# A change to a kernel

A Trainium2 kernel in Tile for eight cores. Each change is traced through the code before it is run; then its result is given, and at the end why.

## The inputs

From the reference program:

~~~python
kernel_name = 'mk_macaron_d1_jaxref_r4_98a085'
_drawn_inputs = setup_float32
def setup_float32(seed: int=0):
    np.random.seed(seed)
    _w = jnp.asarray
    def _L0_attn_setup():
        import jax, jax.numpy as jnp
        import numpy as np
        B, T = (4, 512)
        D_MODEL = 256
        N_HEADS = 8
        HEAD_DIM = 64
        KV_LRANK = 64
        def _orthogonalize_per_head(w):
            chunks = w.reshape(N_HEADS, HEAD_DIM, D_MODEL)
            def ns(m):
                A = m @ m.T
                Bm = 1.5 * jnp.eye(HEAD_DIM, dtype=m.dtype) - 0.5 * A
                return Bm @ m
            return jax.vmap(ns)(chunks).reshape(w.shape)
        key = jax.random.key(0)
        ks = jax.random.split(key, 6)
        def lin(k, out_dim, in_dim):
            bound = 1.0 / np.sqrt(in_dim)
            return jax.random.uniform(k, (out_dim, in_dim), jnp.float32, -bound, bound)
        Wq = _orthogonalize_per_head(lin(ks[0], N_HEADS * HEAD_DIM, D_MODEL))
        return {'x': jax.random.normal(ks[1], (B, T, D_MODEL), jnp.float32), 'Wq': Wq, 'Wkv_down': lin(ks[2], KV_LRANK, D_MODEL), 'Wk_up': lin(ks[3], N_HEADS * HEAD_DIM, KV_LRANK), 'Wv_up': lin(ks[4], N_HEADS * HEAD_DIM, KV_LRANK), 'Wo': lin(ks[5], D_MODEL, N_HEADS * HEAD_DIM)}
    _L0_attn_in = _L0_attn_setup()
    def _L0_ffn_setup():
        import jax, jax.numpy as jnp
        import numpy as np
        B, S, H, I, E = (2, 1024, 256, 128, 8)
        key = jax.random.key(0)
        ks = jax.random.split(key, 5)
        scale_h = 1.0 / np.sqrt(H)
        scale_i = 1.0 / np.sqrt(I)
        return {'hidden_states': jax.random.normal(ks[0], (B, S, H), dtype=jnp.float32), 'gate_w': jax.random.normal(ks[1], (E, H), dtype=jnp.float32) * scale_h, 'w_gate': jax.random.normal(ks[2], (E, I, H), dtype=jnp.float32) * scale_h, 'w_up': jax.random.normal(ks[3], (E, I, H), dtype=jnp.float32) * scale_h, 'w_down': jax.random.normal(ks[4], (E, H, I), dtype=jnp.float32) * scale_i}
    _L0_ffn_in = _L0_ffn_setup()
    _d = {'L0_attn_x': _L0_attn_in['x'], 'L0_attn_Wq': _L0_attn_in['Wq'], 'L0_attn_Wkv_down': _L0_attn_in['Wkv_down'], 'L0_attn_Wk_up': _L0_attn_in['Wk_up'], 'L0_attn_Wv_up': _L0_attn_in['Wv_up'], 'L0_attn_Wo': _L0_attn_in['Wo'], 'L0_ffn_gate_w': _L0_ffn_in['gate_w'], 'L0_ffn_w_gate': _L0_ffn_in['w_gate'], 'L0_ffn_w_up': _L0_ffn_in['w_up'], 'L0_ffn_w_down': _L0_ffn_in['w_down']}
    _x0 = _d['L0_attn_x']
    _d['L0_attn_x'] = jax.random.normal(jax.random.fold_in(jax.random.key(0), 1), (4, 1024, 256), dtype=_x0.dtype)
    del _x0
    return _d
def setup_float32(seed=0):
    import zlib
    import numpy as np
    out = dict(_drawn_inputs(seed))
    spreads = {}
    factors = {'L0_attn_Wq': 3.989,
     'L0_attn_Wkv_down': 4.05,
     'L0_attn_Wk_up': 3.821,
     'L0_attn_Wv_up': 3.5,
     'L0_attn_Wo': 3.448}
    for name, (base, spread) in spreads.items():
        noise = np.random.default_rng([zlib.crc32(name.encode()), seed]).standard_normal(out[name].shape)
        drawn = base * np.exp(spread * noise) if base else spread * noise
        out[name] = jnp.asarray(drawn.astype(out[name].dtype))
    for name, factor in factors.items():
        out[name] = (out[name] * factor).astype(out[name].dtype)
    return out
def setup_inputs():
    return {k: jnp.asarray(v).astype(jnp.bfloat16) for k, v in setup_float32(0).items()}
~~~

## The kernel

This version passes the check below.

~~~python
import contextlib
import concourse.bass as bass
import concourse.tile as tile
from concourse import mybir
from concourse.libnrt import PhysicalAddress, get_dma_mask_from_physical, logical_to_physical_core_id
from concourse.masks import make_identity
F32 = mybir.dt.float32
BF = mybir.dt.bfloat16
HF = mybir.dt.float16
ALU = mybir.AluOpType
ACT = mybir.ActivationFunctionType
AX = mybir.AxisListType
ENG = mybir.EngineType
T = 4
D = 256
E = 8
SHIFT = 60.0
def _core(arm, rank):
    logical = arm.logical - arm.logical % 8 + rank
    phys = logical_to_physical_core_id(logical, arm.node_id_4)
    pa = PhysicalAddress.from_phys(phys, node_id=arm.node_id_4)
    return pa, get_dma_mask_from_physical(arm.pa.phys, phys)
def kernel(tc, ins, outs):
    nc = tc.nc
    v, s, g, pe = nc.vector, nc.scalar, nc.gpsimd, nc.tensor
    out = outs[0]
    x_d = ins["L0_attn_x"][:, :, :].flatten_outer_dims()
    with contextlib.ExitStack() as st:
        const = st.enter_context(tc.tile_pool(name="const", bufs=1))
        work = st.enter_context(tc.tile_pool(name="work", bufs=2))
        ps = st.enter_context(tc.tile_pool(name="ps", bufs=2, space=bass.MemoryType.PSUM))
        def bank(tag, name, shape, dt=F32):
            return ps.tile(list(shape), dt, name=name, tag=tag, bufs={"S": 3, "gut": 2}.get(tag, 1))
        x_sb = const.tile([128, T, D], BF, name="x_sb")
        x_v = x_d.rearrange("(p t) d -> p t d", t=T)
        wg_sb = const.tile([128, E, D], BF, name="wg_sb")
        wu_sb = const.tile([128, E, D], BF, name="wu_sb")
        gw_sb = const.tile([8, D], BF, name="gw_sb")
        wg_v = ins["L0_ffn_w_gate"][:, :, :].rearrange("e i d -> i e d")
        wu_v = ins["L0_ffn_w_up"][:, :, :].rearrange("e i d -> i e d")
        nc.sync.dma_start(out=x_sb[:, 0:2], in_=x_v[:, 0:2])
        nc.scalar.dma_start(out=x_sb[:, 2:4], in_=x_v[:, 2:4])
        nc.sync.dma_start(out=gw_sb[:], in_=ins["L0_ffn_gate_w"][:, :])
        nc.scalar.dma_start(out=wu_sb[:, 0:4], in_=wu_v[:, 0:4])
        nc.sync.dma_start(out=wg_sb[:, 0:4], in_=wg_v[:, 0:4])
        nc.scalar.dma_start(out=wu_sb[:, 4:8], in_=wu_v[:, 4:8])
        nc.sync.dma_start(out=wg_sb[:, 4:8], in_=wg_v[:, 4:8])
        wd_sb = const.tile([128, E, 2, 128], BF, name="wd_sb")
        nc.sync.dma_start(out=wd_sb[:], in_=ins["L0_ffn_w_down"][:, :, :].rearrange("e (h a) i -> h e a i", a=2))
        wkv_sb = const.tile([64, D], BF, name="wkv_sb")
        nc.sync.dma_start(out=wkv_sb[:], in_=ins["L0_attn_Wkv_down"][:, :])
        wq_sb = const.tile([128, 4, D], BF, name="wq_sb")
        nc.sync.dma_start(out=wq_sb[:], in_=ins["L0_attn_Wq"][:, :].rearrange("(j o) d -> o j d", o=128))
        warm = const.tile([128, 512], HF, name="warm")
        v.memset(warm[:], 1.0)
        idh = const.tile([128, 128], HF, name="idh")
        idb = const.tile([128, 128], BF, name="idb")
        make_identity(nc, idh[:])
        make_identity(nc, idb[:])
        mhalf = const.tile([128, T], F32, name="mhalf")
        g.memset(mhalf[:], -0.5)
        em8 = const.tile([128, E], F32, name="em8")
        g.iota(em8[:], pattern=[[1, E]], base=-E, channel_multiplier=0, allow_small_or_imprecise_dtypes=True)
        ones_h = warm[:, 0:128]
        bias_c = const.tile([128, 1], F32, name="bias_c")
        g.memset(bias_c[:], -SHIFT)
        wk_bd = const.tile([128, 4, 128], BF, name="wk_bd")
        wv_bd = const.tile([128, 4, 128], BF, name="wv_bd")
        g.memset(wk_bd[:], 0.0)
        g.memset(wv_bd[:], 0.0)
        for w_bd, nm in ((wk_bd, "L0_attn_Wk_up"), (wv_bd, "L0_attn_Wv_up")):
            src = ins[nm][:, :].rearrange("(j two o) r -> two o j r", two=2, o=64)
            for a in range(2):
                nc.sync.dma_start(out=w_bd[a * 64:(a + 1) * 64, :, a * 64:(a + 1) * 64], in_=src[a])
        wo_sb = const.tile([128, 2, 512], BF, name="wo_sb")
        nc.sync.dma_start(out=wo_sb[:], in_=ins["L0_attn_Wo"][:, :].rearrange("(a m) o -> m a o", a=2))
        CW = 256 + 2 * 66
        mine = const.tile([128, 2, CW], HF, name="mine")
        peer = const.tile([128, 2, CW], HF, name="peer")
        def latT(kv, kt):
            return kv[:, kt // 2, (kt % 2) * 128:(kt % 2 + 1) * 128]
        def ltok(kv, kt):
            o = 256 + (kt % 2) * 66
            return kv[:, kt // 2, o:o + 65]
        def ltoks(c):
            return mine[:, c, 256:].rearrange("p (t r) -> p t r", t=2)
        for c in range(2):
            g.memset(ltoks(c)[:, :, 64:66], 1.0)
        gath = const.tile([128, 8, T, D], BF, name="gath")
        osb = const.tile([128, T, D], BF, name="osb")
        cctx = tc.collective(replica_groups=[list(range(8))], shared_outs=[peer[:], gath[:]], sems=5)
        cc = st.enter_context(cctx)
        s.preload_act_table(ACT.Silu)
        pw = bank("S", "pw", [128, 512])
        for _ in range(9):
            pe.matmul(pw[:], lhsT=ones_h, rhs=warm[:], start=True, stop=True)
        def layernorm(src, n, nm, tag="misc", ev=None):
            stats = work.tile([128, n, 6], F32, name="stats" + nm)
            mv = work.tile([128, n, 2], F32, name="mv" + nm)
            vpe = work.tile([128, n], F32, name="vpe" + nm)
            rstd = work.tile([128, n], F32, name="rstd" + nm)
            xn = work.tile([128, n, D], HF, name="xn" + nm)
            for t in range(n):
                v.bn_stats(stats[:, t, :], src(t))
            for t in range(n):
                v.bn_aggr(mv[:, t, :], stats[:, t, :])
            v.tensor_scalar_add(vpe[:], mv[:, :, 1], 1e-5)
            g.tensor_tensor(out=rstd[:], in0=vpe[:], in1=mhalf[:, :n], op=ALU.pow)
            for t in range(n):
                v.tensor_scalar(out=xn[:, t, :], in0=src(t), scalar1=mv[:, t, 0:1], scalar2=rstd[:, t:t + 1],
                                op0=ALU.subtract, op1=ALU.mult)
            pt = bank(tag, "pt_x", [128, 2, n, 128], HF)
            for t in range(n):
                for c in range(2):
                    last = pe.transpose(pt[:, c, t, :], xn[:, t, c * 128:(c + 1) * 128], idh[:])
            xnT = work.tile([128, 2, n, 128], HF, name="xnT" + nm)
            (ev or v.tensor_copy)(xnT[:], pt[:])
            return xn, xnT, last
        def route(xn, xnT, n, nm, tag="misc", out=None):
            pl = bank(tag, "pl", [128, n, E])
            for t in range(n):
                for c in range(2):
                    pe.matmul(pl[:, t, :], lhsT=xnT[:, c, t, :], rhs=gwT[:, c, :], start=(c == 0), stop=(c == 1))
            mx = work.tile([128, n], F32, name="mx" + nm)
            v.tensor_reduce(out=mx[:], in_=pl[:], axis=AX.X, op=ALU.max)
            th = work.tile([128, n], F32, name="th" + nm)
            with tc.high_priority():
                s.activation(th[:], mx[:], ACT.Tanh, scale=0.5)
            eq = work.tile([128, n, E], F32, name="eq" + nm)
            v.tensor_tensor(out=eq[:], in0=pl[:], in1=mx[:].unsqueeze(2).to_broadcast([128, n, E]), op=ALU.is_equal)
            v.tensor_tensor(out=eq[:], in0=eq[:], in1=em8[:].unsqueeze(1).to_broadcast([128, n, E]), op=ALU.mult)
            rw = work.tile([128, n], F32, name="rw" + nm)
            v.tensor_scalar(out=rw[:], in0=th[:], scalar1=0.5, scalar2=0.5, op0=ALU.mult, op1=ALU.add)
            drw = work.tile([128, n, 128], HF, name="drw" + nm)
            for t in range(n):
                v.tensor_scalar_mul(drw[:, t, :], idh[:], rw[:, t:t + 1])
            px = bank(tag, "px", [128, 2, n, 128])
            for c in range(2):
                for t in range(n):
                    pe.matmul(px[:, c, t, :], lhsT=xn[:, t, c * 128:(c + 1) * 128], rhs=drw[:, t, :], start=True, stop=True)
            xsT = out[0] if out else work.tile([128, 2, n * 128], HF, name="xsT" + nm)
            v.tensor_copy(xsT if out else xsT[:], px[:].rearrange("p c t q -> p c (t q)"))
            sel = work.tile([128, n], F32, name="sel" + nm)
            v.tensor_reduce(out=sel[:], in_=eq[:], axis=AX.X, op=ALU.min)
            dsel = work.tile([128, n, 128], HF, name="dsel" + nm)
            for t in range(n):
                v.tensor_scalar_mul(dsel[:, t, :], idh[:], sel[:, t:t + 1])
            psel = bank(tag, "psel", [128, n * 128])
            pe.matmul(psel[:], lhsT=ones_h, rhs=dsel[:].rearrange("p t q -> p (t q)"), start=True, stop=True)
            selb = out[1] if out else work.tile([128, n * 128], BF, name="selb" + nm)
            with tc.high_priority():
                s.copy(selb if out else selb[:], psel[:])
            return xsT, selb
        def gate_up(pg, pu, e, xsT):
            for w, p in ((wgT, pg), (wuT, pu)):
                for c in range(2):
                    pe.matmul(p, lhsT=w[:, c, e, :], rhs=xsT[:, c, :], start=(c == 0), stop=(c == 1))
        class Experts:
            def __init__(self, xsT, selb, n, m, nm, tag, mul, silu=False, ytag="py"):
                self.xsT, self.selb, self.n, self.m, self.nm, self.tag, self.mul, self.silu = xsT, selb, n, m, nm, tag, mul, silu
                self.steps, self.ytag = E // m, ytag
                self.h = {}
            def act(self, i):
                n, m, q, nm = self.n, self.m, self.n * 128, self.nm
                gu = bank(self.tag, "gu", [128, 2, m * q])
                for k in range(m):
                    gate_up(gu[:, 0, k * q:(k + 1) * q], gu[:, 1, k * q:(k + 1) * q], i * m + k, self.xsT)
                th = work.tile([128, m * q], BF, name="th" + nm)
                with tc.high_priority():
                    self.last = s.activation(th[:], gu[:, 0, :], ACT.Silu if self.silu else ACT.Tanh,
                                             scale=1.0 if self.silu else 0.5)
                um = work.tile([128, m, q], BF, name="um" + nm)
                for k in range(m):
                    v.scalar_tensor_tensor(out=um[:, k, :], in0=self.selb, scalar=float(i * m + k - E),
                                           in1=gu[:, 1, k * q:(k + 1) * q], op0=ALU.is_equal, op1=ALU.mult)
                ga = th
                if not self.silu:
                    ga = work.tile([128, m * q], BF, name="ga" + nm)
                    v.scalar_tensor_tensor(out=ga[:], in0=th[:], scalar=1.0, in1=gu[:, 0, :], op0=ALU.add, op1=ALU.mult)
                self.h[i] = h = work.tile([128, m * q], BF, name="h" + nm, bufs=4)
                eng = self.mul[i] if isinstance(self.mul, (list, tuple)) else self.mul
                eng.tensor_tensor(out=h[:], in0=um[:].rearrange("p i q -> p (i q)"), in1=ga[:], op=ALU.mult)
            def down(self, i):
                n, m, q = self.n, self.m, self.n * 128
                if i == 0:
                    self.py = bank(self.ytag, "py", [128, n, D])
                for k in range(m):
                    for t in range(n):
                        pe.matmul(self.py[:, t, :], lhsT=self.h[i][:, k * q + t * 128:k * q + (t + 1) * 128],
                                  rhs=wdT[:, i * m + k].rearrange("p a m -> p (a m)"),
                                  start=(i == 0 and k == 0 and t == 0), stop=(i == self.steps - 1 and k == m - 1),
                                  skip_group_check=True)
            def run(self, lo=0, hi=None):
                for i in range(lo, self.steps if hi is None else hi):
                    self.act(i)
                    if i:
                        self.down(i - 1)
                if hi is None:
                    self.down(self.steps - 1)
        def ffn_out(py, dst, src, n, k=0.25):
            for t in range(n):
                v.scalar_tensor_tensor(out=dst(t).rearrange("p (m a) -> p a m", a=2),
                                       in0=py[:, t, :].rearrange("p (a m) -> p a m", a=2), scalar=k,
                                       in1=src(t).rearrange("p (m a) -> p a m", a=2), op0=ALU.mult, op1=ALU.add)
        def tiles(buf, t0):
            return lambda t: buf[:, t0 + t, :]
        gwT = const.tile([128, 2, E], BF, name="gwT")
        pt = bank("gut", "pt_gw", [128, 2, E], BF)
        for c in range(2):
            pe.transpose(pt[:, c, :], gw_sb[:, c * 128:(c + 1) * 128], idb[:8, :8])
        s.copy(gwT[:], pt[:])
        wgT = const.tile([128, 2, E, 128], BF, name="wgT")
        wuT = const.tile([128, 2, E, 128], BF, name="wuT")
        wdT = const.tile([128, E, 2, 128], BF, name="wdT")
        def gu_weights(half):
            for dst, srct in ((wuT, wu_sb), (wgT, wg_sb)):
                pt = bank("S", "pt_w", [128, 2, 4, 128], BF)
                for e in range(4):
                    for c in range(2):
                        pe.transpose(pt[:, c, e, :], srct[:, 4 * half + e, c * 128:(c + 1) * 128], idb[:])
                for c in range(2):
                    s.copy(dst[:, c, 4 * half:4 * half + 4, :], pt[:, c])
        def d_weights(half):
            pt = bank("pc", "pt_wd", [128, 4, 2, 128], BF)
            for e in range(4):
                for a in range(2):
                    pe.transpose(pt[:, e, a, :], wd_sb[:, half * 4 + e, a, :], idb[:])
            (s.copy, v.tensor_copy)[half](wdT[:, half * 4:half * 4 + 4], pt[:])
        r1 = []
        xn, xnT, last_t = layernorm(tiles(x_sb, 0), 2, "a")
        r1.append(route(xn, xnT, 2, "a"))
        with tc.issue_after(last_t.ins):
            gu_weights(0)
        xn, xnT, _ = layernorm(tiles(x_sb, 2), 2, "a", "gut")
        r1.append(route(xn, xnT, 2, "a", "gut"))
        with tc.issue_after(last_t.ins):
            gu_weights(1)
            d_weights(0)
            d_weights(1)
        x1 = const.tile([128, T, D], F32, name="x1")
        qbd = const.tile([128, T, 4, 2, 128], HF, name="qbd")
        def project(c):
            ev = (s.copy, v.tensor_copy)[c]
            hn, hT, _ = layernorm(tiles(x1, 2 * c), 2, "a", "misc", ev)
            hTf = hT[:].rearrange("p c t q -> p c (t q)")
            pk = bank("gut", "pk", [128, 256])
            for cc2 in range(2):
                pe.matmul(pk[:], lhsT=wkvT[:, cc2].rearrange("p a r -> p (a r)"), rhs=hTf[:, cc2, :],
                          start=(cc2 == 0), stop=(cc2 == 1))
            ev(mine[:, c, 0:256], pk[:])
            pkt = bank("gut", "pkt", [128, 2, 64])
            for t in range(2):
                for cc2 in range(2):
                    pe.matmul(pkt[:, t, :], lhsT=hT[:, cc2, t, :], rhs=wkvT[:, cc2, 0, :], start=(cc2 == 0), stop=(cc2 == 1))
            ev(ltoks(c)[:, :, 0:64], pkt[:])
            for jj in range(2):
                pq = bank("gut", "pq", [128, 2, 2, 128])
                for i in range(2):
                    for cc2 in range(2):
                        pe.matmul(pq[:, i].rearrange("p t q -> p (t q)"), lhsT=m_sb[:, cc2, 2 * jj + i, :], rhs=hTf[:, cc2, :],
                                  start=(cc2 == 0), stop=(cc2 == 1))
                for a in range(2):
                    (s.copy, v.tensor_copy)[a](
                        qbd[a * 64:(a + 1) * 64, 2 * c:2 * c + 2, 2 * jj:2 * jj + 2, a, :].rearrange("p t i q -> p i t q"),
                        pq[a * 64:(a + 1) * 64])
        for a in range(2):
            v.memset(qbd[(1 - a) * 64:(2 - a) * 64, :, :, a, :], 0.0)
        wkvT = const.tile([128, 2, 2, 64], HF, name="wkvT")
        m_sb = const.tile([128, 2, 4, 128], HF, name="m_sb")
        fa = Experts(r1[0][0], r1[0][1][:], 2, 1, "e1", "S", v, True)
        fb = Experts(r1[1][0], r1[1][1][:], 2, 1, "e1", "S", (v, v, g, g, v, v, v, v), True)
        fa.run()
        ffn_out(fa.py, tiles(x1, 0), tiles(x_sb, 0), 2, 0.5)
        pt = bank("gut", "pt_kv", [128, 2, 64], BF)
        for c in range(2):
            pe.transpose(pt[:, c, :], wkv_sb[:, c * 128:(c + 1) * 128], idb[:64, :64])
        for a in range(2):
            s.copy(wkvT[:, :, a, :], pt[:])
        for c in range(2):
            pm = bank("gut", "pm", [128, 4, 128])
            for j in range(4):
                pe.matmul(pm[:, j, :], lhsT=wq_sb[:, j, c * 128:(c + 1) * 128], rhs=wk_bd[:, j, :], start=True, stop=True)
            s.mul(m_sb[:, c], pm[:], 0.125)
        project(0)
        fb.run(0, 6)
        def send(i, c):
            for arm in tc.SwitchCoreId([ENG.Pool]):
                pa, mask = _core(arm, (arm.logical % 8) ^ 1)
                cc.remote_dma(peer[:, c], mine[:, c], remote_sem=cc.sems[i], pid=pa.pnc, routing_id=pa.rid,
                              dma_engine_mask=mask)
        ctxn = const.tile([128, T, 4, 128], HF, name="ctxn")
        recs = const.tile([128, T, 2, 2, 2], F32, name="recs")
        x2 = const.tile([128, T, D], F32, name="x2")
        class Group:
            def __init__(self, t, kv, combos):
                self.t, self.kv, self.combos = t, kv, combos
                sc = bank("S", "sc", [128, 2, 256])
                for i, (j, kt) in enumerate(combos):
                    pe.matmul(sc[:, i, :], lhsT=latT(kv, kt), rhs=qbd[:, t, j].rearrange("p a q -> p (a q)"),
                              start=True, stop=True)
                self.p = work.tile([128, 2, 2, 128], BF, name="p_sb", bufs=24)
                self.exp = s.activation(self.p[:].rearrange("p i a q -> p i (a q)"), sc[:], ACT.Exp, bias=-SHIFT)
        def reduce(t, jp, groups):
            pc = bank("pc", "pc", [128, 2, 2, 65])
            for n, gr in enumerate(groups):
                for i, (j, kt) in enumerate(gr.combos):
                    for a in range(2):
                        pe.matmul(pc[:, j % 2, a, :], lhsT=gr.p[:, i, a, :], rhs=ltok(gr.kv, kt),
                                  start=(n == 0 and i == 0 and a == 0), stop=(n == len(groups) - 1), skip_group_check=True)
            rec = recs[:, t, jp]
            v.reciprocal(rec, pc[:, :, :, 64])
            v.tensor_tensor(out=ctxn[:, t, 2 * jp:2 * jp + 2, :].rearrange("p j (a r) -> p j a r", a=2),
                            in0=pc[:, :, :, 0:64], in1=rec.unsqueeze(3).to_broadcast([128, 2, 2, 64]), op=ALU.mult)
        def quarter(t, kv, jp, c):
            return [Group(t, kv, [(j, 2 * c), (j, 2 * c + 1)]) for j in (2 * jp, 2 * jp + 1)]
        send(0, 0)
        fb.run(6)
        with tc.issue_after(fb.last.ins):
            s.preload_act_table(ACT.Exp)
        ffn_out(fb.py, tiles(x1, 2), tiles(x_sb, 2), 2, 0.5)
        project(1)
        cc.wait_inc(cc.sems[0], 16, acquire=[peer[:, 0]])
        early = {}
        for kv in (mine, peer):
            for t in range(2):
                for jp in range(2):
                    early.setdefault((t, jp), []).extend(quarter(t, kv, jp, 0))
        send(1, 1)
        cc.wait_inc(cc.sems[1], 16, acquire=[peer[:, 1]])
        woT = const.tile([128, 4, 256], BF, name="woT")
        pt = bank("gut", "pt_wo", [128, 4, 256], BF)
        for j in range(4):
            for a in range(2):
                pe.transpose(pt[:, j, a * 128:(a + 1) * 128], wo_sb[:, a, j * 128:(j + 1) * 128], idb[:])
        v.tensor_copy(woT[:], pt[:])
        w2 = const.tile([128, 4, 256], HF, name="w2")
        for k in range(2):
            pm = bank("gut", "pw2", [128, 2, 256])
            for jj in range(2):
                j = 2 * k + jj
                pe.matmul(pm[:, jj, :], lhsT=wv_bd[:, j, :], rhs=woT[:, j, :], start=True, stop=True)
            v.tensor_copy(w2[:, 2 * k:2 * k + 2], pm[:])
        for t in range(2):
            for kv in (mine, peer):
                for jp in range(2):
                    early[t, jp].extend(quarter(t, kv, jp, 1))
            for jp in range(2):
                reduce(t, jp, early[t, jp])
        def at2(buf, t):
            sl = buf[:, t:t + 1] if isinstance(t, int) else buf[:, bass.ds(t, 1)]
            return sl.rearrange("p o d -> p (o d)") if len(buf.shape) == 3 else sl.rearrange("p o j r -> p (o j r)")
        def out_proj(t):
            ct = at2(ctxn, t)
            pt = bank("misc", "pt_c", [128, 4, 128], HF)
            for j in range(4):
                pe.transpose(pt[:, j, :], ct[:, j * 128:(j + 1) * 128], idh[:])
            ctT = work.tile([128, 4, 128], HF, name="ctT")
            v.tensor_copy(ctT[:], pt[:])
            po = bank("misc", "po", [128, 256])
            for j in range(4):
                pe.matmul(po[:], lhsT=ctT[:, j, :], rhs=w2[:, j, :], start=(j == 0), stop=(j == 3))
            v.tensor_tensor(out=at2(x2, t), in0=po[:], in1=at2(x1, t), op=ALU.add)
        xs_all = const.tile([128, T, 2, 128], HF, name="xs_all")
        sb_all = const.tile([128, T, 128], BF, name="sb_all")
        xn_all = const.tile([128, T, D], HF, name="xn_all")
        def norm2(t):
            xt = at2(x2, t)
            stats = work.tile([128, 6], F32, name="statsb")
            mv = work.tile([128, 2], F32, name="mvb")
            vpe = work.tile([128, 1], F32, name="vpeb")
            rstd = work.tile([128, 1], F32, name="rstdb")
            v.bn_stats(stats[:], xt)
            v.bn_aggr(mv[:], stats[:])
            v.tensor_scalar_add(vpe[:], mv[:, 1:2], 1e-5)
            g.tensor_tensor(out=rstd[:], in0=vpe[:], in1=mhalf[:, 0:1], op=ALU.pow)
            v.tensor_scalar(out=at2(xn_all, t), in0=xt, scalar1=mv[:, 0:1], scalar2=rstd[:], op0=ALU.subtract, op1=ALU.mult)
        def route2(t):
            xn = at2(xn_all, t)
            pt = bank("misc", "pt_x", [128, 2, 128], HF)
            for c in range(2):
                pe.transpose(pt[:, c, :], xn[:, c * 128:(c + 1) * 128], idh[:])
            xnT = work.tile([128, 2, 128], HF, name="xnTb")
            v.tensor_copy(xnT[:], pt[:])
            pl = bank("misc", "pl", [128, E])
            for c in range(2):
                pe.matmul(pl[:], lhsT=xnT[:, c, :], rhs=gwT[:, c, :], start=(c == 0), stop=(c == 1))
            mx = work.tile([128, 1], F32, name="mxb")
            v.tensor_reduce(out=mx[:], in_=pl[:], axis=AX.X, op=ALU.max)
            th = work.tile([128, 1], F32, name="thb")
            s.activation(th[:], mx[:], ACT.Tanh, scale=0.5)
            eq = work.tile([128, E], F32, name="eqb")
            v.scalar_tensor_tensor(out=eq[:], in0=pl[:], scalar=mx[:], in1=em8[:], op0=ALU.is_equal, op1=ALU.mult)
            sel = work.tile([128, 1], F32, name="selb")
            v.tensor_reduce(out=sel[:], in_=eq[:], axis=AX.X, op=ALU.min)
            dsel = work.tile([128, 128], HF, name="dselb")
            v.tensor_scalar_mul(dsel[:], idh[:], sel[:])
            rw = work.tile([128, 1], F32, name="rwb")
            v.tensor_scalar(out=rw[:], in0=th[:], scalar1=0.5, scalar2=0.5, op0=ALU.mult, op1=ALU.add)
            drw = work.tile([128, 128], HF, name="drwb")
            v.tensor_scalar_mul(drw[:], idh[:], rw[:])
            px = bank("misc", "px", [128, 3, 128])
            pe.matmul(px[:, 2, :], lhsT=ones_h, rhs=dsel[:], start=True, stop=True)
            for c in range(2):
                pe.matmul(px[:, c, :], lhsT=xn[:, c * 128:(c + 1) * 128], rhs=drw[:], start=True, stop=True)
            s.copy(at2(sb_all, t), px[:, 2, :])
            v.tensor_copy(at2(xs_all, t), px[:, 0:2, :].rearrange("p c q -> p (c q)"))
        def ffn2(t, tag, silu=False, mul=g, ytag="py"):
            f2 = Experts(at2(xs_all, t).rearrange("p (c q) -> p c q", c=2), at2(sb_all, t), 1, 2, "e2" + tag, tag, mul, silu, ytag)
            f2.t = t
            return f2
        def fin2(f2):
            ffn_out(f2.py, lambda _: at2(osb, f2.t), lambda _: at2(x2, f2.t), 1, 0.5 if f2.silu else 0.25)
        def chain(t):
            with tc.high_priority():
                out_proj(t)
                if t < T - 1:
                    norm2(t)
                    route2(t)
        def attention(t):
            for jp in range(2):
                gs = [gr for c in range(2) for kv in (mine, peer) for gr in quarter(t, kv, jp, c)]
                reduce(t, jp, gs)
            return gs[-1].exp
        chain(0)
        chain(1)
        attention(2)
        chain(2)
        f2 = ffn2(0, "gut")
        f2.run()
        fin2(f2)
        last_exp = attention(3)
        chain(3)
        ok = work.tile([128, T * 8], F32, name="ok")
        rf = recs[:].rearrange("p t i j a -> p (t i j a)")
        v.tensor_scalar(out=ok[:], in0=rf, scalar1=2.0 ** -100, scalar2=None, op0=ALU.is_ge)
        v.scalar_tensor_tensor(out=ok[:], in0=rf, scalar=2.0 ** 100, in1=ok[:], op0=ALU.is_le, op1=ALU.mult)
        okm = work.tile([128, 1], HF, name="okm")
        v.tensor_reduce(out=okm[:], in_=ok[:], axis=AX.X, op=ALU.min)
        pf = bank("pc", "pf", [1, 1])
        pe.matmul(pf[:], lhsT=okm[:], rhs=ones_h[:, 0:1], start=True, stop=True)
        flag = const.tile([1, 1], mybir.dt.int32, name="flag")
        v.tensor_copy(flag[:], pf[:])
        with tc.issue_after(last_exp.ins):
            with tc.high_priority():
                s.preload_act_table(ACT.Silu)
        def exact():
            qf = qbd[:].rearrange("p t j a q -> p (t j a) q")
            cf = ctxn[:].rearrange("p t j (a r) -> p (t j a) r", a=2)
            with tc.For_i(0, T) as t:
                with tc.For_i(0, 8) as j:
                    i = t * 8 + j
                    sp = []
                    mxs = work.tile([128, 2], F32, name="mxs")
                    for h, kv in enumerate((mine, peer)):
                        sq = bank("S", "sq", [128, 2, 256])
                        for c in range(2):
                            pe.matmul(sq[:, c, :], lhsT=qf[:, bass.ds(i, 1), :].rearrange("p o q -> p (o q)"),
                                      rhs=kv[:, c, 0:256], start=True, stop=True)
                        v.tensor_reduce(out=mxs[:, h:h + 1], in_=sq[:].rearrange("p c k -> p (c k)"), axis=AX.X, op=ALU.max)
                        sp.append(sq)
                    nm = work.tile([128, 1], F32, name="nmx")
                    v.tensor_reduce(out=nm[:], in_=mxs[:], axis=AX.X, op=ALU.max, negate=True)
                    pt = bank("gut", "pt_p", [128, 8, 128], BF)
                    for h in range(2):
                        pq = work.tile([128, 512], BF, name="pq_sb")
                        s.activation(pq[:], sp[h][:].rearrange("p c k -> p (c k)"), ACT.Exp, bias=nm[:])
                        for k in range(4):
                            pe.transpose(pt[:, 4 * h + k, :], pq[:, k * 128:(k + 1) * 128], idb[:])
                    pT = work.tile([128, 8, 128], BF, name="pT_sb")
                    v.tensor_copy(pT[:], pt[:])
                    po = bank("pc", "pcx", [128, 65])
                    for k in range(8):
                        pe.matmul(po[:], lhsT=pT[:, k, :], rhs=ltok((mine, peer)[k // 4], k % 4), start=(k == 0), stop=(k == 7))
                    rc = work.tile([128, 1], F32, name="rcx")
                    v.reciprocal(rc[:], po[:, 64:65])
                    v.tensor_scalar(out=cf[:, bass.ds(i, 1), :].rearrange("p o r -> p (o r)"),
                                    in0=po[:, 0:64], scalar1=rc[:], scalar2=None, op0=ALU.mult)
                out_proj(t)
                norm2(t)
                route2(t)
                f2 = ffn2(t, "gut", True)
                f2.run()
                fin2(f2)
        count = nc.values_load(flag[0:1, 0:1], min_val=0, max_val=128)
        with tc.If(count < 128):
            exact()
        of = out[:, :, :].flatten_outer_dims().rearrange("(r p t) d -> r p t d", r=8, t=T)
        def gather(i, lo, hi):
            for arm in tc.SwitchCoreId([ENG.Pool, ENG.SP]):
                r = arm.logical % 8
                if r == 0:
                    nc.sync.dma_start(out=of[0][:, lo:hi], in_=osb[:, lo:hi])
                    n = sum(get_dma_mask_from_physical(_core(arm, q)[0].phys, arm.pa.phys).bit_count() for q in range(1, 8))
                    cc.wait_inc(cc.sems[2 + i], n, acquire=[gath[:, :, lo:hi]])
                    for q in range(1, 8, 2):
                        q2 = min(q + 2, 8)
                        nc.sync.dma_start(out=of[q:q2, :, lo:hi].rearrange("r p t d -> p r t d"), in_=gath[:, q:q2, lo:hi])
                else:
                    pa, mask = _core(arm, 0)
                    cc.remote_dma(gath[:, r, lo:hi], osb[:, lo:hi], remote_sem=cc.sems[2 + i], pid=pa.pnc,
                                  routing_id=pa.rid, dma_engine_mask=mask)
        with tc.high_priority():
            norm2(3)
            route2(3)
        f1 = ffn2(1, "gut", True, (v, g, v, g))
        f1.run()
        fin2(f1)
        gather(0, 0, 2)
        f2 = ffn2(2, "S", True, (g, v, g, v), "pc")
        f2.run()
        fin2(f2)
        f3 = ffn2(3, "gut", True, v)
        f3.run(0, 2)
        gather(1, 2, 3)
        f3.run(2)
        fin2(f3)
        gather(2, 3, 4)
def input_shard_spec():
    return {"L0_attn_x": (("core_a", "core_b"), "hbm", None)}
~~~

## The check

Each version is built for the chip and then run in the instruction-level simulator with its race detector on. The run must end, and the outputs must be finite and agree with the reference within bounds. A version can fail by a data race, a semaphore race, a deadlock, NaN or inf, wrong values, a read of memory that it has not written, or a refusal by the build. The simulator fills memory that was never written with NaN and refuses most reads of bytes that still belong to an earlier tile. Tile gives a tile its slot at its first write; tiles of one tag take their slots in the order in which the code first writes them, while other ready work may be reordered; a deadlock over slots is found when the kernel is built. The race detector takes semaphore waits and drains, with what follows from them, as order. Queue order serves between TensorE's matmuls and transposes, except in the row-tile case below; on another engine it does not order a compute instruction's write after an earlier compute instruction's read, whatever the distance. It also counts as data races, when nothing orders them, two engines on one PSUM bank and 32-partition quadrant, reads included; two matmuls from different row tiles of one tiling mode into one bank and quadrant; and two Pool instructions in which different Q7 cores both read or both write the same 16 partitions, the cores being counted from each operand's start partition. A wait on an engine's compute instruction covers its earlier compute instructions. Most reads of SBUF or PSUM bytes last written under another tensor's name are refused, padding included.

## Change 1, to the kernel above

~~~diff
--- before.py
+++ after.py
@@ -87,8 +87,11 @@
         for c in range(2):
             g.memset(ltoks(c)[:, :, 64:66], 1.0)
         gath = const.tile([128, 8, T, D], BF, name="gath")
+        redo = const.tile([128, 8, T, D], BF, name="redo")
         osb = const.tile([128, T, D], BF, name="osb")
-        cctx = tc.collective(replica_groups=[list(range(8))], shared_outs=[peer[:], gath[:]], sems=5)
+        okm = const.tile([128, 1], HF, name="okm")
+        oks = const.tile([128, 8, 1], HF, name="oks")
+        cctx = tc.collective(replica_groups=[list(range(8))], shared_outs=[peer[:], gath[:], redo[:], oks[:]], sems=8)
         cc = st.enter_context(cctx)
         s.preload_act_table(ACT.Silu)
         pw = bank("S", "pw", [128, 512])
@@ -346,6 +349,21 @@
                     early[t, jp].extend(quarter(t, kv, jp, 1))
             for jp in range(2):
                 reduce(t, jp, early[t, jp])
+        of = out[:, :, :].flatten_outer_dims().rearrange("(r p t) d -> r p t d", r=8, t=T)
+        def gather(i, lo, hi, buf=gath):
+            for arm in tc.SwitchCoreId([ENG.Pool, ENG.SP]):
+                r = arm.logical % 8
+                if r == 0:
+                    nc.sync.dma_start(out=of[0][:, lo:hi], in_=osb[:, lo:hi])
+                    n = sum(get_dma_mask_from_physical(_core(arm, q)[0].phys, arm.pa.phys).bit_count() for q in range(1, 8))
+                    cc.wait_inc(cc.sems[2 + i], n, acquire=[buf[:, :, lo:hi]])
+                    for q in range(1, 8, 2):
+                        q2 = min(q + 2, 8)
+                        nc.sync.dma_start(out=of[q:q2, :, lo:hi].rearrange("r p t d -> p r t d"), in_=buf[:, q:q2, lo:hi])
+                else:
+                    pa, mask = _core(arm, 0)
+                    cc.remote_dma(buf[:, r, lo:hi], osb[:, lo:hi], remote_sem=cc.sems[2 + i], pid=pa.pnc,
+                                  routing_id=pa.rid, dma_engine_mask=mask)
         def at2(buf, t):
             sl = buf[:, t:t + 1] if isinstance(t, int) else buf[:, bass.ds(t, 1)]
             return sl.rearrange("p o d -> p (o d)") if len(buf.shape) == 3 else sl.rearrange("p o j r -> p (o j r)")
@@ -413,9 +431,8 @@
         def chain(t):
             with tc.high_priority():
                 out_proj(t)
-                if t < T - 1:
-                    norm2(t)
-                    route2(t)
+                norm2(t)
+                route2(t)
         def attention(t):
             for jp in range(2):
                 gs = [gr for c in range(2) for kv in (mine, peer) for gr in quarter(t, kv, jp, c)]
@@ -428,18 +445,15 @@
         f2 = ffn2(0, "gut")
         f2.run()
         fin2(f2)
+        gather(0, 0, 1)
         last_exp = attention(3)
         chain(3)
         ok = work.tile([128, T * 8], F32, name="ok")
         rf = recs[:].rearrange("p t i j a -> p (t i j a)")
         v.tensor_scalar(out=ok[:], in0=rf, scalar1=2.0 ** -100, scalar2=None, op0=ALU.is_ge)
         v.scalar_tensor_tensor(out=ok[:], in0=rf, scalar=2.0 ** 100, in1=ok[:], op0=ALU.is_le, op1=ALU.mult)
-        okm = work.tile([128, 1], HF, name="okm")
         v.tensor_reduce(out=okm[:], in_=ok[:], axis=AX.X, op=ALU.min)
-        pf = bank("pc", "pf", [1, 1])
-        pe.matmul(pf[:], lhsT=okm[:], rhs=ones_h[:, 0:1], start=True, stop=True)
-        flag = const.tile([1, 1], mybir.dt.int32, name="flag")
-        v.tensor_copy(flag[:], pf[:])
+        cc.remote_dma_broadcast_einops(oks[:], okm[:], remote_sem=cc.sems[6], repeat="R p f -> S p R f")
         with tc.issue_after(last_exp.ins):
             with tc.high_priority():
                 s.preload_act_table(ACT.Silu)
@@ -481,39 +495,31 @@
                 f2 = ffn2(t, "gut", True)
                 f2.run()
                 fin2(f2)
-        count = nc.values_load(flag[0:1, 0:1], min_val=0, max_val=128)
-        with tc.If(count < 128):
+        with tc.issue_after(last_exp.ins):
+            f1 = ffn2(1, "gut", True, (v, g, v, g))
+            f1.run()
+            fin2(f1)
+            f2 = ffn2(2, "S", True, v, "pc")
+            f2.run(0, 2)
+            gather(1, 1, 2)
+            f2.run(2)
+            fin2(f2)
+            f3 = ffn2(3, "gut", True, v)
+            f3.run(0, 2)
+            gather(2, 2, 3)
+            f3.run(2)
+            fin2(f3)
+        gather(3, 3, 4)
+        cc.wait_inc(cc.sems[6], 16, acquire=[oks[:]])
+        pf = bank("misc", "pf", [1, 8])
+        pe.matmul(pf[:], lhsT=ones_h[:, 0:1], rhs=oks[:].rearrange("p r f -> p (r f)"), start=True, stop=True)
+        flag = const.tile([1, 1], mybir.dt.int32, name="flag")
+        sm = const.tile([1, 1], F32, name="sm")
+        v.tensor_reduce(out=sm[:], in_=pf[:], axis=AX.X, op=ALU.add)
+        v.tensor_copy(flag[:], sm[:])
+        count = nc.values_load(flag[0:1, 0:1], min_val=0, max_val=1024)
+        with tc.If(count < 1024):
             exact()
-        of = out[:, :, :].flatten_outer_dims().rearrange("(r p t) d -> r p t d", r=8, t=T)
-        def gather(i, lo, hi):
-            for arm in tc.SwitchCoreId([ENG.Pool, ENG.SP]):
-                r = arm.logical % 8
-                if r == 0:
-                    nc.sync.dma_start(out=of[0][:, lo:hi], in_=osb[:, lo:hi])
-                    n = sum(get_dma_mask_from_physical(_core(arm, q)[0].phys, arm.pa.phys).bit_count() for q in range(1, 8))
-                    cc.wait_inc(cc.sems[2 + i], n, acquire=[gath[:, :, lo:hi]])
-                    for q in range(1, 8, 2):
-                        q2 = min(q + 2, 8)
-                        nc.sync.dma_start(out=of[q:q2, :, lo:hi].rearrange("r p t d -> p r t d"), in_=gath[:, q:q2, lo:hi])
-                else:
-                    pa, mask = _core(arm, 0)
-                    cc.remote_dma(gath[:, r, lo:hi], osb[:, lo:hi], remote_sem=cc.sems[2 + i], pid=pa.pnc,
-                                  routing_id=pa.rid, dma_engine_mask=mask)
-        with tc.high_priority():
-            norm2(3)
-            route2(3)
-        f1 = ffn2(1, "gut", True, (v, g, v, g))
-        f1.run()
-        fin2(f1)
-        gather(0, 0, 2)
-        f2 = ffn2(2, "S", True, (g, v, g, v), "pc")
-        f2.run()
-        fin2(f2)
-        f3 = ffn2(3, "gut", True, v)
-        f3.run(0, 2)
-        gather(1, 2, 3)
-        f3.run(2)
-        fin2(f3)
-        gather(2, 3, 4)
+            gather(5, 0, T, redo)
 def input_shard_spec():
     return {"L0_attn_x": (("core_a", "core_b"), "hbm", None)}
~~~

### Trace

1. Inventory, in the diff's order.
 - New const tiles `redo` [128,8,T,D] BF, `okm` [128,1] HF and `oks` [128,8,1] HF. `shared_outs` gains `redo` and `oks`, and `sems` goes from 5 to 8.
 - `gather` moves up and gains `buf=gath`.
 - `chain(t)` runs `norm2`/`route2` for t=3 too.
 - `gather(0, 0, 1)` follows `fin2(f2)` of token tile 0. The local `flag` sum goes, and `okm` is broadcast into `oks` on `cc.sems[6]`.
 - The fast FFNs for tiles 1 to 3 and their gathers move in front of the branch, partly under `issue_after(last_exp.ins)`. `f2` multiplies on `v` only.
 - After them come `cc.wait_inc(cc.sems[6], 16, ...)`, `pf` [1,8] in tag "misc", `sm`, `flag`, the threshold 1024, and `gather(5, 0, T, redo)` inside `tc.If`.

2. Space. `redo` adds 8·4·256·2 = 16384 bytes per partition; the other new tiles are a few bytes. The const pool comes to about 106 KB with it (gath 16384, redo 16384, qbd 8192, and the weights and their transposes most of the rest). In `work`, `p_sb` is 24·1024 = 24576 bytes and the other tiles are mostly 2 KiB or less. The usable size is about 208 KiB by the Trainium skill's "SBUF — State Buffer" page, so the limit is not close.

3. PSUM tags: S 3, gut 2, misc 1, pc 1, py 1, which is 8 banks. `pf` moves from "pc" to "misc", at 32 bytes. No tag is new.

4. Semaphore indices. `send` uses 0 and 1. The gathers use `cc.sems[2 + i]` for i = 0,1,2,3, which is 2 to 5; i = 5 gives 7, and the broadcast uses 6. The highest index is 7 under `sems=8`. Each is met by one wait only, so no increment of one gather can satisfy another's wait.

5. Gather counts. Rank 0 waits for the summed `bit_count()` over q = 1..7, and each rank q sends once per i with that same mask. The slice width does not enter the count. With lo:hi = 0:1, 1:2, 2:3 and 3:4, the writes to `gath` are disjoint in t and in r. Rank 0 reads q = 1..7 only, so the unwritten slot 0 of `gath` is never read. `q2` runs 3, 5, 7, 8 and covers all seven.

6. Is `osb` complete at each send? `fin2` of tile 0 writes `osb[:, 0]` before `gather(0,0,1)`. `fin2(f1)` writes tile 1 before `gather(1,1,2)`, `fin2(f2)` tile 2 before `gather(2,2,3)`, and `fin2(f3)` tile 3 before `gather(3,3,4)`. These are tracked reads of the same tile, so each send follows its writer.

7. Can the early waits deadlock between cores? Rank 0 blocks on Pool in `gather(0)` until ranks 1 to 7 have sent tile 0. Their tile 0 needs only their own work and the pair exchange. Rank 1 needs rank 0's `send(0,0)` and `send(1,1)`, and rank 0's tile 0 attention itself reads `mine[:, 1]` and `peer[:, 1]`; `send(1,1)` is traced well before and depends on `project(1)`. A nonzero rank waits on rank 0 next only at `cc.sems[6]`, and rank 0's broadcast needs no rank that waits for it. Pool work behind the wait, such as the `pow` in `norm2(3)`, is delayed only. No cycle forms.

8. Slots. `f2` takes "pc" for its `py` after the reduces of `attention(3)`; `pf` no longer sits between them. `f1` takes "py" after tile 0's `py` is read by `fin2`, and `f3` after `f1`. Inside "misc", `route2(3)` uses pt_x, pl and px in order, then `pf`. In `f2.run(0, 2)`: act 0, act 1, down 0; then `f2.run(2)`: act 2, down 1, act 3, down 2, down 3. All four downs occur, with start at i=0 and stop at i=3. The h tiles have four buffers for four steps.

9. Does `issue_after` hold something it should not? It binds only instructions on the engine of `last_exp`, ScalarE. Those are the Silu activations of tiles 1 to 3, and `attention(3)`'s exponentials do not depend on them. The gathers in the block are on Pool and SP. No reverse edge appears.

10. `oks`. Each core writes `okm` by the reduce over `ok`, after all `recs` through t=3 exist. The pattern "R p f -> S p R f" sends each sender R into slot R on every receiver S, which matches [128, 8, 1]. The wait is 16. With eight senders sharing 16 engines, two increments each give 16; the line that fixes this split is inside the collective and is not printed. The wait acquires all of `oks` before the matmul reads it.

11. Flag arithmetic. lhsT [128,1] of ones and rhs [128,8] give [1,8], each 128 when all rows are fine; the reduce gives 1024.0, exactly representable, and `flag` is int32 1024, within `max_val=1024`. Operands are HF in SBUF, with F32 in PSUM. VectorE reads one PSUM input. The sum is over the same eight flags on every core, so all cores branch alike, and rank 0's wait on semaphore 7 inside the branch is matched.

12. Is the branch taken for these inputs? Scores have spread about 16, so row maxima lie near 50 to 80; exp with shift 60 gives reciprocals well within 2^±100. The branch is likely skipped.

13. If it is taken: `exact()` rewrites ctxn, x2 and all of `osb` after the sends that read `osb`, which are tracked reads. It sends into `redo`, not `gath`, so a remote write cannot overtake rank 0's reads of `gath`. The rewrite of `of` follows the first stores as tracked writes to one DRAM tensor.

14. Table and pending Tanh: `route2(3)`'s Tanh can fall near the Silu preload. A missing function would give wrong values with no fault by the Trainium skill's "ScalarE: Activation LUTs" page, but that page says a compiler pass puts a load before every activation that needs one, and lists tanh with `exp_and_others` and with `sigmoid_and_others`.

15. Weighing. No certain fault was found. The riskiest new access is the matmul's read of `oks`, closed by `cc.wait_inc(cc.sems[6], 16, acquire=[oks[:]])` provided the broadcast's total is 16; next is a collective send inside `tc.If`. The forecast is a pass.

Verdict before the run: it passes the check (chance of passing: 74 in 100).

### Result

The version passed the check.

## Why change 1 passed

A near version read memory that it had not written, or went out of bounds:

~~~text
concourse.bass_interp.WorkerFailure: Worker process crashed during simulation: 1 (exit code 1), 2 (exit code 1), 3 (exit code 1), 4 (exit code 1), 5 (exit code 1), 6 (exit code 1), 7 (exit code 1), 8 (exit code 1)
Worker 1 raised RuntimeError: Attempt to read data for sbuf tensor xs_all_2026 (id: 164) accessed memory that's uninitialized
(The other workers' errors are in this exception's `raised`, and on stderr.)
~~~

From that version to this one:

~~~diff
--- before.py
+++ after.py
@@ -432,7 +432,6 @@
             with tc.high_priority():
                 out_proj(t)
-                if t < T - 1:
-                    norm2(t)
-                    route2(t)
+                norm2(t)
+                route2(t)
         def attention(t):
             for jp in range(2):
~~~

The place that could most easily break is token tile 3's routing. The change deletes the block `with tc.high_priority(): norm2(3); route2(3)` that stood just before `f1 = ffn2(1, ...)`, and `ffn2(3, "gut", True, v)` still reads `at2(xs_all, t)` and `at2(sb_all, t)`. Only `route2` writes those slices: `s.copy(at2(sb_all, t), ...)` and `v.tensor_copy(at2(xs_all, t), ...)`.

In this version `chain(t)` calls `norm2(t)` and `route2(t)` without a condition, so `chain(3)` writes them before `f3` is traced.

The near version differs only there: it keeps `if t < T - 1:`, so with T = 4 tile 3 is skipped and nothing before the branch writes `xs_all[:, 3]`. The matmuls in `gate_up` then read NaN-filled bytes, which the message names: "sbuf tensor xs_all_2026 ... uninitialized". The `route2(t)` inside `exact()` is defined earlier, but `exact()` is called only under `tc.If`, after the fast path. The rule comes from the message and the check: most reads need an earlier write of those bytes.

The new read of `oks` holds because `cc.wait_inc(cc.sems[6], 16, acquire=[oks[:]])` makes the later matmul wait, and eight pushing senders add 2 each, 16 in all.

On a chip. No chip run of this version is shown, and a pass in the simulator leaves that open.

The trace in hindsight. The decisive fact, that `chain(3)` now runs `norm2(3)` and `route2(3)`, is only listed in step 1, which leaves out the deletion of the old block; step 8 uses `route2(3)` for slots, and no step asks who writes `xs_all[:, 3]`.

False: step 7, "Rank 0 blocks on Pool in `gather(0)`"; `cc.wait_inc` holds no engine by default, the reads of `gath` wait. Also step 7, "Pool work behind the wait ... is delayed only": none is held.

Step 13 concerns only the taken branch, and the result does not say whether it was taken.

Step 10 left the 16 to unprinted lines; 8 senders times 2 confirms it. Step 12's skipped branch is a guess.

To carry over. When a change deletes a block that computed one index's data, find the line that now writes that index before each remaining reader, and check any guard such as `t < T - 1` on it.
